# A change to a kernel

A Trainium2 kernel in Tile for eight cores. Each change is traced through the code before it is run; then its result is given, and at the end why.

## The reference

~~~python
import numpy as np
import jax
import jax.numpy as jnp
def _softmax(x, axis=-1):
    return jax.nn.softmax(x, axis=axis)
def _gelu(x):
    return jax.nn.gelu(x, approximate=True)
def _silu(x):
    return jax.nn.silu(x)
def _sigmoid(x):
    return jax.nn.sigmoid(x)
def _layernorm(x, axis=-1, eps=1e-05):
    m = jnp.mean(x, axis=axis, keepdims=True)
    v = jnp.var(x, axis=axis, keepdims=True)
    return (x - m) / jnp.sqrt(v + eps)
def _scatter_add(tgt, idx, src, axis=0):
    return tgt.at[idx].add(src)
def _segment_sum(src, seg, n):
    return jax.ops.segment_sum(src, seg, n)
kernel_name = 'mk_seq_preln_d1_jaxref_r8_d914cf'
def setup_float32(seed: int=0):
    np.random.seed(seed)
    _w = jnp.asarray
    def _L0_attn_setup():
        import jax, jax.numpy as jnp
        import numpy as np
        N_HEADS = 16
        HEAD_DIM = 64
        DIM = 128
        BATCH = 2
        SEQ = 256
        key = jax.random.key(0)
        ks = jax.random.split(key, 6)
        hd = N_HEADS * HEAD_DIM
        scale_in = 1.0 / np.sqrt(DIM)
        scale_out = 1.0 / np.sqrt(hd)
        return {'x': jax.random.normal(ks[0], (BATCH, SEQ, DIM), dtype=jnp.float32), 'Wq': jax.random.normal(ks[1], (DIM, hd), dtype=jnp.float32) * scale_in, 'Wk': jax.random.normal(ks[2], (DIM, hd), dtype=jnp.float32) * scale_in, 'Wv': jax.random.normal(ks[3], (DIM, hd), dtype=jnp.float32) * scale_in, 'Wo': jax.random.normal(ks[4], (hd, DIM), dtype=jnp.float32) * scale_out, 'bo': jnp.zeros((DIM,), dtype=jnp.float32)}
    _L0_attn_in = _L0_attn_setup()
    def _L0_ffn_setup():
        import jax, jax.numpy as jnp
        import numpy as np
        NUM_EXPERTS = 160
        TOP_K = 8
        ROUTED_SCALE = 2.5
        HIDDEN = 128
        INTER = 64
        key = jax.random.key(0)
        ks = jax.random.split(key, 7)
        B, S = (1, 256)
        return {'hidden_states': jax.random.normal(ks[0], (B, S, HIDDEN), dtype=jnp.float32), 'router_w': jax.random.normal(ks[1], (NUM_EXPERTS, HIDDEN), dtype=jnp.float32) * 0.02, 'expert_bias': jnp.zeros((NUM_EXPERTS,), dtype=jnp.float32), 'w_gate': jax.random.normal(ks[2], (NUM_EXPERTS, INTER, HIDDEN), dtype=jnp.float32) * 0.02, 'w_down': jax.random.normal(ks[3], (NUM_EXPERTS, HIDDEN, INTER), dtype=jnp.float32) * 0.02, 'w_gate_shared': jax.random.normal(ks[4], (INTER, HIDDEN), dtype=jnp.float32) * 0.02, 'w_down_shared': jax.random.normal(ks[5], (HIDDEN, INTER), dtype=jnp.float32) * 0.02}
    _L0_ffn_in = _L0_ffn_setup()
    _d = {'L0_attn_x': _L0_attn_in['x'], 'L0_attn_Wq': _L0_attn_in['Wq'], 'L0_attn_Wk': _L0_attn_in['Wk'], 'L0_attn_Wv': _L0_attn_in['Wv'], 'L0_attn_Wo': _L0_attn_in['Wo'], 'L0_attn_bo': _L0_attn_in['bo'], 'L0_ffn_router_w': _L0_ffn_in['router_w'], 'L0_ffn_expert_bias': _L0_ffn_in['expert_bias'], 'L0_ffn_w_gate': _L0_ffn_in['w_gate'], 'L0_ffn_w_down': _L0_ffn_in['w_down'], 'L0_ffn_w_gate_shared': _L0_ffn_in['w_gate_shared'], 'L0_ffn_w_down_shared': _L0_ffn_in['w_down_shared']}
    _x0 = _d['L0_attn_x']
    _d['L0_attn_x'] = jax.random.normal(jax.random.fold_in(jax.random.key(0), 1), (16, 256, 128), dtype=_x0.dtype)
    del _x0
    return _d
def reference_float32(L0_attn_x, L0_attn_Wq, L0_attn_Wk, L0_attn_Wv, L0_attn_Wo, L0_attn_bo, L0_ffn_router_w, L0_ffn_expert_bias, L0_ffn_w_gate, L0_ffn_w_down, L0_ffn_w_gate_shared, L0_ffn_w_down_shared):
    def _L0_attn_ref(x, Wq, Wk, Wv, Wo, bo):
        import jax, jax.numpy as jnp
        import numpy as np
        N_HEADS = 16
        HEAD_DIM = 64
        DIM = 128
        BATCH = 2
        SEQ = 256
        b, s, _ = x.shape
        q = (x @ Wq).reshape(b, s, N_HEADS, HEAD_DIM)
        k = (x @ Wk).reshape(b, s, N_HEADS, HEAD_DIM)
        v = (x @ Wv).reshape(b, s, N_HEADS, HEAD_DIM)
        dot = jnp.einsum('bihd,bkhd->bhik', q, k)
        w = jax.nn.softmax(dot / jnp.sqrt(jnp.float32(HEAD_DIM)), axis=-1)
        a = jnp.einsum('bhij,bjhd->bihd', w, v)
        a = a.reshape(b, s, N_HEADS * HEAD_DIM)
        return a @ Wo + bo
    def _L0_ffn_ref(hidden_states, router_w, expert_bias, w_gate, w_down, w_gate_shared, w_down_shared):
        import jax, jax.numpy as jnp
        import numpy as np
        NUM_EXPERTS = 160
        TOP_K = 8
        ROUTED_SCALE = 2.5
        HIDDEN = 128
        INTER = 64
        B, S, H = hidden_states.shape
        x = hidden_states.reshape(-1, H)
        T = x.shape[0]
        logits = x @ router_w.T + expert_bias[None, :]
        probs = jax.nn.sigmoid(logits)
        top_w, top_idx = jax.lax.top_k(probs, TOP_K)
        top_w = top_w / (jnp.sum(top_w, axis=-1, keepdims=True) + 1e-09)
        top_w = top_w * ROUTED_SCALE
        combine = jnp.zeros((T, NUM_EXPERTS), dtype=x.dtype)
        combine = combine.at[jnp.arange(T)[:, None], top_idx].set(top_w)
        h1 = jax.nn.silu(jnp.einsum('th,eih->eti', x, w_gate))
        h1w = h1 * combine.T[:, :, None]
        routed = jnp.einsum('eti,ehi->th', h1w, w_down)
        shared = jax.nn.silu(x @ w_gate_shared.T) @ w_down_shared.T
        return (routed + shared).reshape(B, S, H)
    x = L0_attn_x
    x = x + _L0_attn_ref(_layernorm(x, axis=-1), L0_attn_Wq, L0_attn_Wk, L0_attn_Wv, L0_attn_Wo, L0_attn_bo)
    x = x + _L0_ffn_ref(_layernorm(x, axis=-1), L0_ffn_router_w, L0_ffn_expert_bias, L0_ffn_w_gate, L0_ffn_w_down, L0_ffn_w_gate_shared, L0_ffn_w_down_shared)
    return x
_drawn_inputs = setup_float32
def setup_float32(seed=0):
    import zlib
    import numpy as np
    out = dict(_drawn_inputs(seed))
    spreads = {'L0_attn_bo': (0.0, 0.1), 'L0_ffn_expert_bias': (0.0, 0.578)}
    factors = {'L0_ffn_router_w': 3.685,
     'L0_ffn_w_gate': 3.522,
     'L0_ffn_w_down': 3.508,
     'L0_ffn_w_gate_shared': 3.117,
     'L0_ffn_w_down_shared': 3.07}
    for name, (base, spread) in spreads.items():
        noise = np.random.default_rng([zlib.crc32(name.encode()), seed]).standard_normal(out[name].shape)
        drawn = base * np.exp(spread * noise) if base else spread * noise
        out[name] = jnp.asarray(drawn.astype(out[name].dtype))
    for name, factor in factors.items():
        out[name] = (out[name] * factor).astype(out[name].dtype)
    return out
def setup_inputs():
    return {k: jnp.asarray(v).astype(jnp.bfloat16) for k, v in setup_float32(0).items()}
def reference(**inputs):
    out = reference_float32(**{k: v.astype(jnp.float32) for k, v in inputs.items()})
    return jax.tree.map(lambda v: v.astype(jnp.bfloat16), out)
~~~

## The kernel

This version passes the check below.

~~~python
import re
import concourse.bass as bass
from concourse import mybir
from concourse.masks import make_identity
BF = mybir.dt.bfloat16
F32 = mybir.dt.float32
ACTF = mybir.ActivationFunctionType
ALU = mybir.AluOpType
AX = mybir.AxisListType
ORDER = """
xT0 xTc0 xT1 q02 xTc1 k00 q02e k03 k10 k00e k03e q01 k10e k01 q01e q03 k01e q00 q03e k02 A1 k02e q00e v10 A3 E1 v10e v01 k13 wg1 v01e E3 q11
A7 k13e wg0 wg1e q11e A4 v00 E7 wg0e wd1 wd0 v00e E4 k12 A2 wd0e B1 E2 wd1e A6 B4 N1 q12 E6 N4 A0 q13 q12e v31 E0 A5 k12e v11 q13e v31e B0
v11e A14 N0 v20 E5 v30 v20e B3 B2 v30e N3 B6 A15 E14 N2 sw N6 T0 E15 swc A11 B7 T0e E11 B5 k11 N7 O0 k11e v21 A10 X0 v21e A13 N5 q10 E10 B11
La0 T1 N11 E13 B14 A9 q10e B10 E9 Lb0 A12 T1e R0 E12 Rc0 A8 N14 L0 O1 Lg0 E8 N10 B9 G0 Ka0 Th0 B12 Pb0 N9 G1 U0 Kb0 B8 X1 B13 N12 C0 La1 S10
N13 Ss0 gt0 G2 U1 C0e S20 B15 N8 U2 G3 N15 T2 U3 Lb1 gs0 G4 T2e R1 T3 U4 Rc1 G5 Sx0 T3e L1 S11 G6 U5 Lg1 O3 Ka1 U6 O2 M0 G7 FLa X3 Ss1 X2
Th1 M1 G8 Pb1 U7 S21 La2 D0 Sx1 D1 U8 M2 G9 La3 gt1 D2 U9 Kb1 gs1 G10 M3 C1 U10 G11 Lb3 C1e D3 U11 M4 G12 Lb2 R3 D4 M5 U12 G13 Rc3 M6 L3 R2
G14 U13 Rc2 M7 L2 D5 U14 Lg2 D6 Lg3 M8 D7 Th2 Th3 Ka2 D8 Pb3 Pb2 M9 S13 gt2 G15 Ss3 gs2 G16 U15 M10 D9 Ka3 S12 U16 S23 D10 Sx3 G17 M11 Ss2
gt3 G18 Kb3 U17 FLb M12 S22 C3 gs3 FLc U18 D11 C3e G19 M13 G20 U19 F0 D12 M14 D13 U20 Sx2 M15 G21 D14 Kb2 U21 M16 C2 M17 D15 C2e G22 D16 M18
U22 G23 M19 D17 U23 G24 D18 U24 G25 D19 U25 G26 F1 M20 U26 G27 D20 M21 U27 G28 M22 D21 U28 G29 M23 D22 U29 M24 G30 D23 M25 U30 G31 M26 D24
U31 G32 M27 D25 U32 G33 M28 D26 U33 G34 M29 D27 U34 G35 M30 D28 U35 D29 M31 G36 F2 M32 G37 U36 D30 D31 U37 M33 D32 M34 D33 M35 G38 G39 M36
U38 D34 D35 U39 M37 D36 M38 D37 M39 D38 D39 F3
"""
ENG = dict(p.split(":") for p in """
q00e:D k00e:A q01e:D k01e:A q02e:A k02e:A q03e:D k03e:D v00e:D v01e:D v10e:D v11e:A q10e:D k10e:A q11e:D k11e:D q12e:D k12e:D q13e:A k13e:D
v20e:D v21e:A v30e:A v31e:D wg0e:D wd0e:D wg1e:A wd1e:D T0e:D C0e:D T1e:D C1e:D T2e:D C2e:D T3e:D C3e:D
""".split())
MESH = ("core_a", "core_b", "hbm")
def input_shard_spec():
    return {
        "L0_attn_x": (MESH, None, None),
        "L0_ffn_w_gate": (MESH, None, None),
        "L0_ffn_w_down": (MESH, None, None),
    }
def kernel(tc, ins, outs):
    nc = tc.nc
    x_in = ins["L0_attn_x"]
    out = outs[0]
    NT, NB, H, D, E, NP = 4, 2, 16, 64, 160, 8
    groups = [list(range(8))]
    from contextlib import ExitStack
    ctx = ExitStack()
    with ctx:
        const = ctx.enter_context(tc.tile_pool(name="const", bufs=1))
        work = ctx.enter_context(tc.tile_pool(name="work", bufs=2))
        pexp = ctx.enter_context(tc.tile_pool(name="pexp", bufs=5))
        cbp = ctx.enter_context(tc.tile_pool(name="cbp", bufs=12))
        moe = ctx.enter_context(tc.tile_pool(name="moe", bufs=3))
        dram = ctx.enter_context(tc.tile_pool(name="dram", bufs=1, space=bass.MemoryType.DRAM))
        ps2 = ctx.enter_context(tc.tile_pool(name="ps2", bufs=2, space=bass.MemoryType.PSUM))
        ps1 = ctx.enter_context(tc.tile_pool(name="ps1", bufs=4, space=bass.MemoryType.PSUM))
        x_sb = const.tile([128, NT, 128], BF, name="x_sb")
        nc.sync.dma_start(
            out=x_sb[:].rearrange("p (b t) d -> p b (t d)", b=2), in_=x_in[:, :, :].rearrange("b (p t) d -> p b (t d)", t=2)
        )
        wq = const.tile([128, 1024], BF, name="wq")
        wk = const.tile([128, 1024], BF, name="wk")
        wv = const.tile([128, 1024], BF, name="wv")
        nc.scalar.dma_start(out=wq[:], in_=ins["L0_attn_Wq"][:, :])
        nc.sync.dma_start(out=wk[:], in_=ins["L0_attn_Wk"][:, :])
        nc.scalar.dma_start(out=wv[:], in_=ins["L0_attn_Wv"][:, :])
        wg_n = const.tile([128, 10, 128], BF, name="wg_n")
        nc.sync.dma_start(out=wg_n[:], in_=ins["L0_ffn_w_gate"][:, :, :].rearrange("e i h -> (e i) h").rearrange("(p f) h -> p f h", f=10))
        wd_n = const.tile([128, 20, 64], BF, name="wd_n")
        nc.sync.dma_start(out=wd_n[:], in_=ins["L0_ffn_w_down"][:, :, :].rearrange("e h i -> h e i"))
        bo_b = const.tile([128, 128], BF, name="bo_b")
        nc.sync.dma_start(out=bo_b[:], in_=ins["L0_attn_bo"][:].partition_broadcast(128))
        rw_a = const.tile([128, 128], BF, name="rw_a")
        rw_b = const.tile([32, 128], BF, name="rw_b")
        nc.sync.dma_start(out=rw_a[:], in_=ins["L0_ffn_router_w"][0:128, :])
        nc.sync.dma_start(out=rw_b[:], in_=ins["L0_ffn_router_w"][128:160, :])
        wo = const.tile([128, 8, 128], BF, name="wo")
        nc.sync.dma_start(out=wo[:], in_=ins["L0_attn_Wo"][:, :].rearrange("(k p) d -> p k d", p=128))
        wgs = const.tile([64, 128], BF, name="wgs")
        wds = const.tile([128, 64], BF, name="wds")
        nc.sync.dma_start(out=wgs[:], in_=ins["L0_ffn_w_gate_shared"][:, :])
        nc.sync.dma_start(out=wds[:], in_=ins["L0_ffn_w_down_shared"][:, :])
        eb_b = const.tile([128, E], BF, name="eb_b")
        nc.sync.dma_start(out=eb_b[:], in_=ins["L0_ffn_expert_bias"][:].partition_broadcast(128))
        ident = const.tile([128, 128], BF, name="ident")
        make_identity(nc, ident[:])
        mhalf = const.tile([128, NT], F32, name="mhalf")
        warm = const.tile([128, 512], BF, name="warm")
        va = [[const.tile([128, 8, 65], BF, name=f"va{t}{h}") for h in range(2)] for t in range(NT)]
        wgsT = const.tile([128, 128], BF, name="wgsT")
        wdsT = const.tile([128, 128], BF, name="wdsT")
        xn = const.tile([128, NT, 128], BF, name="xn")
        xnT = [const.tile([128, 256], BF, name=f"xnT{b}") for b in range(NB)]
        wmine = [const.tile([128, 10, 128], BF, name=f"wmine{h}") for h in range(2)]
        wallg = const.tile([128, 8, 1280], BF, name="wallg")
        walld = const.tile([128, 8, 1280], BF, name="walld")
        qT = [[const.tile([128, 2, 256], BF, name=f"qT{b}{h}") for h in range(4)] for b in range(NB)]
        kT = [[const.tile([128, 2, 256], BF, name=f"kT{b}{h}") for h in range(4)] for b in range(NB)]
        xb = [const.tile([128, 128], F32, name=f"xb{g}") for g in range(NT)]
        rwT = const.tile([128, E], BF, name="rwT")
        x1 = [const.tile([128, 128], F32, name=f"x1{g}") for g in range(NT)]
        gs = [const.tile([128, 1], F32, name=f"gs{g}") for g in range(NT)]
        x2T = [const.tile([128, 128], BF, name=f"x2T{g}") for g in range(NT)]
        rcs = const.tile([128, NT, H], F32, name="rcs")
        ob = [const.tile([128, 2, 128], BF, name=f"ob{b}") for b in range(NB)]
        oall = [const.tile([128, 8, 256], BF, name=f"oall{b}") for b in range(NB)]
        cbq = []
        ones = const.tile([128, 1], BF, name="ones")
        good = const.tile([128, 2], BF, name="good")
        goods = const.tile([128, 8, 2], BF, name="goods")
        flag = const.tile([1, 1], mybir.dt.int32, name="flag")
        st = {}
        def ln_stats(src, n):
            stt = work.tile([128, n, 6], F32, name="ln_st", tag="ln_st")
            mv = work.tile([128, n, 2], F32, name="ln_mv", tag="ln_mv")
            for i in range(n):
                nc.vector.bn_stats(out=stt[:, i, :], in_=src[:, i, :])
            for i in range(n):
                nc.vector.bn_aggr(out=mv[:, i, :], in_=stt[:, i, :])
            ve = work.tile([128, n], F32, name="ln_ve", tag="ln_ve")
            nc.vector.tensor_scalar_add(ve[:], mv[:, :, 1], 1e-5)
            rs = work.tile([128, n], F32, name="ln_rs", tag="ln_rs")
            nc.gpsimd.tensor_tensor(out=rs[:], in0=ve[:], in1=mhalf[:, 0:n], op=ALU.pow)
            return mv, rs
        def ln_apply(src, dst, n, mv, rs, eng=nc.vector):
            for i in range(n):
                eng.tensor_scalar(
                    out=dst[:, i, :],
                    in0=src[:, i, :],
                    scalar1=mv[:, i, 0:1],
                    scalar2=rs[:, i : i + 1],
                    op0=ALU.subtract,
                    op1=ALU.mult,
                )
        def evac(n, dst, src):
            if ENG[n] == "A":
                nc.scalar.copy(dst, src)
            else:
                nc.vector.tensor_copy(dst, src)
        def xT(b):
            pt = st["xT", b] = ps1.tile([128, 256], BF, name="pt", tag="one")
            for i in range(2):
                nc.tensor.transpose(pt[:, i * 128 : (i + 1) * 128], xn[:, 2 * b + i, :], ident[:])
        def xTc(b):
            nc.vector.tensor_copy(xnT[b][:], st.pop(("xT", b))[:])
        def q(b, u, w=wq, key="q"):
            ps = st[key, b, u] = ps1.tile([128, 2, 256], F32, name="qk", tag="one")
            for j in range(2):
                p = 2 * u + j
                nc.tensor.matmul(ps[:, j, :], lhsT=w[:, p * 128 : (p + 1) * 128], rhs=xnT[b][:], start=True, stop=True)
        def k(b, u):
            q(b, u, wk, "k")
        def qe(b, u):
            evac(f"q{b}{u}e", qT[b][u][:], st.pop(("q", b, u))[:])
        def ke(b, u):
            evac(f"k{b}{u}e", kT[b][u][:], st.pop(("k", b, u))[:])
        def v(t, h):
            ps = st["v", t, h] = ps1.tile([128, 512], F32, name="vv", tag="one")
            tt = t % 2 * 128
            nc.tensor.matmul(ps[:], lhsT=xnT[t // 2][:, tt : tt + 128], rhs=wv[:, h * 512 : (h + 1) * 512], start=True, stop=True)
        def ve(t, h):
            evac(f"v{t}{h}e", va[t][h][:, :, 0:64], st.pop(("v", t, h))[:].rearrange("p (h d) -> p h d", d=64))
        def wg(h):
            pw = st["wg", h] = ps1.tile([128, 5, 128], BF, name="pw", tag="one")
            for i in range(5):
                nc.tensor.transpose(pw[:, i, :], wg_n[:, 5 * h + i, :], ident[:])
        def wd(h):
            pw = st["wd", h] = ps1.tile([128, 5, 128], BF, name="pw", tag="one")
            for i in range(5):
                t = 5 * h + i
                nc.tensor.transpose(pw[:, i, :], wd_n[:, 2 * t : 2 * t + 2, :].rearrange("p a i -> p (a i)"), ident[:])
        def wge(h):
            view = wmine[0][:].rearrange("p k f -> p (k f)").rearrange("p (q f) -> p f q", f=10)
            evac(f"wg{h}e", view[:, 5 * h : 5 * h + 5, :], st.pop(("wg", h))[:])
            gather("g")
        def wde(h):
            evac(f"wd{h}e", wmine[1][:, 5 * h : 5 * h + 5, :], st.pop(("wd", h))[:])
            gather("d")
        def gather(which):
            st["n", which] = st.get(("n", which), 0) + 1
            for i, (w, dst) in enumerate((("g", wallg), ("d", walld))):
                if st.get(("n", w)) == 2 and (w == "g" or st.get(("n", "g")) == 3):
                    st["n", w] = 3
                    with tc.collective(replica_groups=groups, shared_outs=[dst[:]], sems=1) as cc:
                        (recv,) = cc.sems
                        inc = cc.remote_dma_broadcast_einops(
                            dst[:], wmine[i][:].rearrange("p k f -> p (k f)"), remote_sem=recv, repeat="R p f -> S p R f"
                        )
                        cc.wait_inc(recv, inc, acquire=[dst[:]])
        def sw():
            pr = ps1.tile([128, E], BF, name="pr", tag="one")
            nc.tensor.transpose(pr[:, 0:128], rw_a[:], ident[:])
            nc.tensor.transpose(pr[:, 128:160], rw_b[:], ident[0:32, 0:32])
            pg = ps1.tile([128, 2, 128], BF, name="pg", tag="one")
            nc.tensor.transpose(pg[:, 0, 0:64], wgs[:], ident[0:64, 0:64])
            nc.tensor.transpose(pg[0:64, 1, :], wds[:], ident[:])
            st["sw"] = pr, pg
        def swc():
            pr, pg = st.pop("sw")
            nc.vector.tensor_copy(rwT[:], pr[:])
            nc.vector.tensor_copy(wgsT[:, 0:64], pg[:, 0, 0:64])
            nc.vector.tensor_copy(wdsT[0:64, :], pg[0:64, 1, :])
        def A(n):
            g, u = divmod(n, 4)
            b, it = divmod(g, 2)
            ps = st["A", n] = ps2.tile([128, 2, 512], F32, name="s_ji", tag="two")
            for pp in range(2):
                for jt in range(2):
                    for o in range(2):
                        r = slice(64 * o, 64 * o + 64)
                        c0 = (2 * pp + jt) * 128
                        nc.tensor.matmul(
                            ps[:, o, c0 : c0 + 128],
                            lhsT=kT[b][u][r, pp, jt * 128 : jt * 128 + 128],
                            rhs=qT[b][u][r, pp, it * 128 : it * 128 + 128],
                            start=True,
                            stop=True,
                        )
        def E_(n):
            e = st["E", n] = pexp.tile([128, 2, 512], BF, name="pT", tag="pT")
            nc.scalar.activation(e[:], st.pop(("A", n))[:], ACTF.Exp, scale=0.125)
        def B(n):
            g, u = divmod(n, 4)
            b, it = divmod(g, 2)
            e = st.pop(("E", n))
            po = st["B", n] = ps1.tile([128, 4, 65], F32, name="po", tag="one")
            for c in range(4):
                pp, o = divmod(c, 2)
                h = 4 * u + c
                for jt in range(2):
                    c0 = (2 * pp + jt) * 128
                    nc.tensor.matmul(
                        po[:, c, :],
                        lhsT=e[:, o, c0 : c0 + 128],
                        rhs=va[2 * b + jt][h // 8][:, h % 8, :],
                        start=(jt == 0),
                        stop=(jt == 1),
                    )
        def N(n):
            g, u = divmod(n, 4)
            if ("at", g) not in st:
                st["at", g] = work.tile([128, 1024], BF, name="a_sb", tag="a_sb", bufs=4)
            po = st.pop(("B", n))
            rc = rcs[:, g, 4 * u : 4 * u + 4].unsqueeze(2)
            nc.vector.reciprocal(rc, po[:, :, 64:65])
            nc.vector.tensor_tensor(
                out=st["at", g][:, u * 256 : (u + 1) * 256].rearrange("p (c d) -> p c d", d=64),
                in0=po[:, :, 0:64],
                in1=rc.to_broadcast([128, 4, 64]),
                op=ALU.mult,
            )
        def T(g):
            pa = st["T", g] = ps1.tile([128, 8, 128], BF, name="pa", tag="one")
            at = st.pop(("at", g))
            for i in range(8):
                nc.tensor.transpose(pa[:, i, :], at[:, i * 128 : (i + 1) * 128], ident[:])
        def Te(g):
            st["aT", g] = work.tile([128, 8, 128], BF, name="aT", tag="aT")
            evac(f"T{g}e", st["aT", g][:], st.pop(("T", g))[:])
        def O(g):
            aT = st.pop(("aT", g))
            pw_ = st["O", g] = ps1.tile([128, 128], F32, name="pwo", tag="one")
            for i in range(8):
                nc.tensor.matmul(pw_[:], lhsT=aT[:, i, :], rhs=wo[:, i, :], start=(i == 0), stop=(i == 7))
        def X(g):
            nc.vector.tensor_tensor(out=x1[g][:], in0=st.pop(("O", g))[:], in1=xb[g][:], op=ALU.add)
        def La(g):
            st["ln", g] = ln_stats(x1[g][:].unsqueeze(1), 1)
        def Lb(g):
            x2 = st["x2", g] = work.tile([128, 1, 128], BF, name="x2", tag="x2")
            ln_apply(x1[g][:].unsqueeze(1), x2, 1, *st.pop(("ln", g)))
        def R(g):
            pt = st["R", g] = ps1.tile([128, 128], BF, name="pt2", tag="one")
            nc.tensor.transpose(pt[:], st.pop(("x2", g))[:, 0, :], ident[:])
        def Rc(g):
            nc.vector.tensor_copy(x2T[g][:], st.pop(("R", g))[:])
        def L(g):
            pl = st["L", g] = ps1.tile([128, E], F32, name="pl", tag="one")
            nc.tensor.matmul(pl[:], lhsT=x2T[g][:], rhs=rwT[:], start=True, stop=True)
        def Lg(g):
            lg = st["lg", g] = work.tile([128, E], F32, name="lg", tag="lg")
            nc.vector.tensor_tensor(out=lg[:], in0=st.pop(("L", g))[:], in1=eb_b[:], op=ALU.add)
        def Th(g):
            th = st["th", g] = work.tile([128, E], F32, name="th", tag="th")
            nc.scalar.activation(th[:], st["lg", g][:], ACTF.Tanh, scale=0.5)
        def Pb(g):
            pb = st["pb", g] = work.tile([128, E], F32, name="pb", tag="pb")
            nc.scalar.activation(pb[:], st.pop(("th", g))[:], ACTF.Copy, scale=0.5, bias=0.5)
        def Ka(g):
            lg = st["lg", g]
            t8 = st["t8", g] = work.tile([128, 8], F32, name="t8", tag="t8")
            nc.vector.max(out=t8[:], in_=lg[:])
            rep = st["rep", g] = work.tile([128, E], F32, name="rep", tag="rep")
            nc.vector.match_replace(out=rep[:], in_to_replace=t8[:], in_values=lg[:], imm_value=-3.0e38)
        def Kb(g):
            cw = st["cw", g] = work.tile([128, 8, 20], BF, name="cw", tag="cw")
            rep, pb = st.pop(("rep", g)), st.pop(("pb", g))
            for a in range(2):
                nc.vector.scalar_tensor_tensor(
                    out=cw[:].rearrange("p k (q a) -> p q k a", a=2)[:, :, :, a],
                    in0=rep[:].rearrange("p (q k a) -> p q k a", k=8, a=2)[:, :, :, a],
                    scalar=-2.9e38,
                    in1=pb[:].rearrange("p (q k a) -> p q k a", k=8, a=2)[:, :, :, a],
                    op0=ALU.is_lt,
                    op1=ALU.mult,
                )
        def gt(g):
            t = st["gt", g] = work.tile([128, 8], F32, name="gtt", tag="gtt")
            nc.scalar.activation(t[:], st["t8", g][:], ACTF.Tanh, scale=0.5)
        def gs_(g):
            t = st.pop(("gt", g))
            nc.vector.tensor_scalar(out=t[:], in0=t[:], scalar1=0.5, scalar2=0.5, op0=ALU.mult, op1=ALU.add)
            nc.vector.tensor_reduce(out=gs[g][:], in_=t[:], op=ALU.add, axis=AX.X)
            nc.vector.tensor_scalar(out=gs[g][:], in0=gs[g][:], scalar1=1e-9, scalar2=0.4, op0=ALU.add, op1=ALU.mult)
            nc.vector.reciprocal(gs[g][:], gs[g][:])
        def C(g):
            cw = st.pop(("cw", g))
            pc = st["C", g] = ps1.tile([20, 8, 128], BF, name="pc", tag="one")
            for i in range(8):
                nc.tensor.transpose(pc[:, i, :], cw[:, i, :], ident[:])
        def Ce(g):
            crow = work.tile([20, 8, 128], BF, name="crow", tag="crow")
            evac(f"C{g}e", crow[:], st.pop(("C", g))[:])
            st["crow", g] = crow
            spread()
        def spread():
            while len(cbq) < 40 and ("crow", len(cbq) // 10) in st and len(cbq) - pos["m"] < 12:
                crow, qq = st["crow", len(cbq) // 10], len(cbq) % 10
                cbt = cbp.tile([128, 8, 128], BF, name="cbt", tag="cbt")
                src = crow[2 * qq : 2 * qq + 2, :, :].rearrange("a k t -> a (k t)").unsqueeze(1).to_broadcast([2, 64, 1024])
                nc.sync.dma_start(out=cbt[:].rearrange("p k t -> p (k t)"), in_=src)
                cbq.append(cbt)
        def S1(g):
            z = st["S1", g] = ps1.tile([128, 128], F32, name="zs", tag="one")
            nc.tensor.matmul(z[:], lhsT=wgsT[:], rhs=x2T[g][:], start=True, stop=True)
        def Ss(g):
            s = st["ss", g] = moe.tile([128, 128], BF, name="ss", tag="ss", bufs=2)
            nc.scalar.activation(s[:], st.pop(("S1", g))[:], ACTF.Silu)
        def S2(g):
            ph = st["S2", g] = ps1.tile([128, 128], F32, name="ph", tag="one")
            nc.tensor.matmul(ph[:], lhsT=st.pop(("ss", g))[:], rhs=wdsT[:], start=True, stop=True)
        def Sx(g):
            nc.vector.tensor_tensor(out=x1[g][:], in0=st.pop(("S2", g))[:], in1=x1[g][:], op=ALU.add)
        def G(i):
            g, c = divmod(i, 10)
            z = st["z", i] = ps2.tile([128, 8, 128], F32, name="z", tag="two")
            for j in range(8):
                r, kk = divmod(8 * c + j, 10)
                nc.tensor.matmul(z[:, j, :], lhsT=wallg[:, r, kk * 128 : (kk + 1) * 128], rhs=x2T[g][:], start=True, stop=True)
        def U(i):
            s = st["s", i] = moe.tile([128, 8, 128], BF, name="s", tag="s", bufs=12)
            nc.scalar.activation(s[:], st.pop(("z", i))[:], ACTF.Silu)
        def M(i):
            hw = st["hw", i] = moe.tile([128, 8, 128], BF, name="hw", tag="hw")
            nc.vector.tensor_tensor(out=hw[:], in0=st.pop(("s", i))[:], in1=cbq[i][:], op=ALU.mult)
            pos["m"] = i + 1
            spread()
        def D_(i):
            g, c = divmod(i, 10)
            if c == 0:
                st["acc", g] = ps1.tile([128, 128], F32, name="acc", tag="one")
            hw = st.pop(("hw", i))
            for j in range(8):
                r, kk = divmod(8 * c + j, 10)
                nc.tensor.matmul(
                    st["acc", g][:],
                    lhsT=hw[:, j, :],
                    rhs=walld[:, r, kk * 128 : (kk + 1) * 128],
                    start=(c == 0 and j == 0),
                    stop=(c == 9 and j == 7),
                )
        def F(g):
            b, it = divmod(g, 2)
            nc.vector.scalar_tensor_tensor(
                out=ob[b][:, it, :], in0=st.pop(("acc", g))[:], scalar=gs[g][:], in1=x1[g][:], op0=ALU.mult, op1=ALU.add
            )
            if it == 0:
                return
            with tc.collective(replica_groups=groups, shared_outs=[oall[b][:]], sems=1) as cc:
                (recv,) = cc.sems
                inc = cc.remote_dma_broadcast_einops(
                    oall[b][:], ob[b][:].rearrange("p a f -> p (a f)"), remote_sem=recv, repeat="R p f -> S p R f"
                )
                cc.wait_inc(recv, inc, acquire=[oall[b][:]])
            dst = out[:, :, :].rearrange("(r b) (p t) d -> b p r (t d)", b=2, t=2)[b]
            nc.sync.dma_start(out=dst, in_=oall[b][:])
        def FLa():
            mm = work.tile([128, 2], F32, name="mm", tag="mm")
            flat = rcs[:].rearrange("p g h -> p (g h)")
            nc.vector.tensor_reduce(out=mm[:, 0:1], in_=flat, op=ALU.max, axis=AX.X)
            nc.vector.tensor_reduce(out=mm[:, 1:2], in_=flat, op=ALU.min, axis=AX.X)
            nc.vector.tensor_scalar(out=mm[:, 0:1], in0=mm[:, 0:1], scalar1=2.0**40, scalar2=None, op0=ALU.is_le)
            nc.vector.scalar_tensor_tensor(
                out=good[:, 0:1], in0=mm[:, 1:2], scalar=2.0**-60, in1=mm[:, 0:1], op0=ALU.is_ge, op1=ALU.mult
            )
            with tc.collective(replica_groups=groups, shared_outs=[goods[:]], sems=1) as cc:
                (recv,) = cc.sems
                inc = cc.remote_dma_broadcast_einops(goods[:], good[:], remote_sem=recv, repeat="R p f -> S p R f")
                cc.wait_inc(recv, inc, acquire=[goods[:]])
        def FLb():
            pf = st["FL"] = ps1.tile([1, 16], F32, name="pf", tag="one")
            nc.tensor.matmul(pf[:], lhsT=ones[:, 0:1], rhs=goods[:].rearrange("p r f -> p (r f)"), start=True, stop=True)
        def FLc():
            cnt = work.tile([1, 1], F32, name="cnt", tag="cnt")
            nc.vector.tensor_reduce(out=cnt[:], in_=st.pop("FL")[:], op=ALU.add, axis=AX.X)
            nc.vector.tensor_scalar(out=flag[:], in0=cnt[:], scalar1=1023.5, scalar2=None, op0=ALU.is_lt)
        def safe_attention(g):
            b, it = divmod(g, 2)
            at = st["at", g] = work.tile([128, 1024], BF, name="a_sb", tag="a_sb", bufs=4)
            for p in range(8):
                ps = ps1.tile([128, 2, 256], F32, name="s_ij", tag="one")
                for o in range(2):
                    r = slice(64 * o, 64 * o + 64)
                    nc.tensor.matmul(
                        ps[:, o, :],
                        lhsT=qT[b][p // 2][r, p % 2, it * 128 : it * 128 + 128],
                        rhs=kT[b][p // 2][r, p % 2, :],
                        start=True,
                        stop=True,
                    )
                mx = work.tile([128, 2], F32, name="mx", tag="mx")
                nc.vector.tensor_reduce(out=mx[:], in_=ps[:], op=ALU.max, axis=AX.X)
                nc.vector.tensor_scalar_mul(mx[:], mx[:], -0.125)
                e = pexp.tile([128, 2, 512], BF, name="pT", tag="pT")
                for o in range(2):
                    nc.scalar.activation(e[:, o, 0:256], ps[:, o, :], ACTF.Exp, scale=0.125, bias=mx[:, o : o + 1])
                pe = ps1.tile([128, 4, 128], BF, name="pe", tag="one")
                for o in range(2):
                    for jt in range(2):
                        nc.tensor.transpose(pe[:, 2 * o + jt, :], e[:, o, jt * 128 : jt * 128 + 128], ident[:])
                eT = pexp.tile([128, 2, 512], BF, name="pT", tag="pT")
                nc.vector.tensor_copy(eT[:, 0, :], pe[:].rearrange("p a t -> p (a t)"))
                po = ps1.tile([128, 2, 65], F32, name="po", tag="one")
                for o in range(2):
                    h = 2 * p + o
                    for jt in range(2):
                        c0 = (2 * o + jt) * 128
                        nc.tensor.matmul(
                            po[:, o, :],
                            lhsT=eT[:, 0, c0 : c0 + 128],
                            rhs=va[2 * b + jt][h // 8][:, h % 8, :],
                            start=(jt == 0),
                            stop=(jt == 1),
                        )
                rc = work.tile([128, 2, 1], F32, name="rc", tag="rc")
                nc.vector.reciprocal(rc[:], po[:, :, 64:65])
                nc.vector.tensor_tensor(
                    out=at[:, p * 128 : (p + 1) * 128].rearrange("p (c d) -> p c d", d=64),
                    in0=po[:, :, 0:64],
                    in1=rc[:].to_broadcast([128, 2, 64]),
                    op=ALU.mult,
                )
        def redo():
            for key in [kk for kk in st if isinstance(kk, tuple) and kk[0] == "crow"]:
                st.pop(key)
            cbq.clear()
            pos["m"] = 0
            for g in range(NT):
                safe_attention(g)
                for name in "T Te O X La Lb R Rc L Lg Th Pb Ka Kb C Ce S1 Ss S2 Sx gt gs".split():
                    stage[name](g)
                for i in range(10 * g, 10 * g + 10):
                    for name in "GUMD":
                        stage[name](i)
                F(g)
        pos = {"m": 0}
        stage = {
            "xT": xT, "xTc": xTc, "q": q, "k": k, "v": v, "qe": qe, "ke": ke, "ve": ve, "wg": wg, "wd": wd, "wge": wge, "wde": wde,
            "sw": sw, "swc": swc, "A": A, "E": E_, "B": B, "N": N, "T": T, "Te": Te, "O": O, "X": X, "La": La, "Lb": Lb, "R": R,
            "Rc": Rc, "L": L, "Lg": Lg, "Th": Th, "Pb": Pb, "Ka": Ka, "Kb": Kb, "gt": gt, "gs": gs_, "C": C, "Ce": Ce, "S1": S1,
            "Ss": Ss, "S2": S2, "Sx": Sx, "G": G, "U": U, "M": M, "D": D_, "F": F,
        }
        stage |= {"FLa": FLa, "FLb": FLb, "FLc": FLc}
        def run(name):
            m = re.fullmatch(r"(S[12]|[A-Za-z]+)(\d*)(e?)", name)
            fn, num, tail = m.groups()
            args = [int(c) for c in num] if fn in ("q", "k", "v") else [int(num)] if num else []
            stage[fn + tail](*args)
        EN = mybir.EngineType
        with tc.manual_schedule(engines={EN.PE, EN.Activation, EN.DVE}):
            V, S = nc.vector.tensor_copy, nc.scalar.copy
            nc.vector.memset(mhalf[:], -0.5)
            nc.vector.memset(ones[:], 1.0)
            nc.vector.memset(good[:], 0.0)
            nc.vector.memset(warm[:], 0.0)
            for t in range(NT):
                for h in range(2):
                    nc.vector.memset(va[t][h][:, :, 64:65], 1.0)
            nc.vector.memset(wgsT[:], 0.0)
            nc.vector.memset(wdsT[:], 0.0)
            pwarm = ps2.tile([128, 2, 512], F32, name="pwarm", tag="two")
            for i in range(9):
                nc.tensor.matmul(pwarm[:, 0, :], lhsT=warm[:, 0:128], rhs=warm[:], start=True, stop=True)
            ln = [ln_stats(x_sb[:, 2 * b : 2 * b + 2, :], 2) for b in range(2)]
            for b in range(2):
                ln_apply(x_sb[:, 2 * b : 2 * b + 2, :], xn[:, 2 * b : 2 * b + 2, :], 2, *ln[b])
            for i in range(NT):
                nc.gpsimd.tensor_tensor(out=xb[i][:], in0=x_sb[:, i, :], in1=bo_b[:], op=ALU.add)
            for name in ORDER.split():
                run(name)
            bad = nc.values_load(flag[0:1, 0:1], min_val=0, max_val=1)
            with tc.If(bad > 0):
                redo()
~~~

## The check

Each version is built for the chip and then run in the instruction-level simulator with its race detector on. The run must end, and the outputs must be finite and agree with the reference within bounds. A version can fail by a data race, a semaphore race, a deadlock, NaN or inf, wrong values, a read of memory that it has not written, or a refusal by the build. The simulator fills memory that was never written with NaN and refuses most reads of bytes that still belong to an earlier tile. Tile gives a tile its slot at its first write; tiles of one tag take their slots in the order in which the code first writes them, while other ready work may be reordered; a deadlock over slots is found when the kernel is built.

## Change 1, to the kernel above

~~~diff
--- before.py
+++ after.py
@@ -24,6 +24,7 @@
 q00e:D k00e:A q01e:D k01e:A q02e:A k02e:A q03e:D k03e:D v00e:D v01e:D v10e:D v11e:A q10e:D k10e:A q11e:D k11e:D q12e:D k12e:D q13e:A k13e:D
 v20e:D v21e:A v30e:A v31e:D wg0e:D wd0e:D wg1e:A wd1e:D T0e:D C0e:D T1e:D C1e:D T2e:D C2e:D T3e:D C3e:D
 """.split())
+SHIFT = 40.0
 MESH = ("core_a", "core_b", "hbm")
 def input_shard_spec():
     return {
@@ -102,7 +103,9 @@
         ones = const.tile([128, 1], BF, name="ones")
         good = const.tile([128, 2], BF, name="good")
         goods = const.tile([128, 8, 2], BF, name="goods")
+        shift = const.tile([128, 1], F32, name="shift")
         flag = const.tile([1, 1], mybir.dt.int32, name="flag")
+        DQ = [nc.sync]
         st = {}
         def ln_stats(src, n):
             stt = work.tile([128, n, 6], F32, name="ln_st", tag="ln_st")
@@ -212,7 +215,7 @@
                         )
         def E_(n):
             e = st["E", n] = pexp.tile([128, 2, 512], BF, name="pT", tag="pT")
-            nc.scalar.activation(e[:], st.pop(("A", n))[:], ACTF.Exp, scale=0.125)
+            nc.scalar.activation(e[:], st.pop(("A", n))[:], ACTF.Exp, scale=0.125, bias=shift[:])
         def B(n):
             g, u = divmod(n, 4)
             b, it = divmod(g, 2)
@@ -322,7 +325,7 @@
                 crow, qq = st["crow", len(cbq) // 10], len(cbq) % 10
                 cbt = cbp.tile([128, 8, 128], BF, name="cbt", tag="cbt")
                 src = crow[2 * qq : 2 * qq + 2, :, :].rearrange("a k t -> a (k t)").unsqueeze(1).to_broadcast([2, 64, 1024])
-                nc.sync.dma_start(out=cbt[:].rearrange("p k t -> p (k t)"), in_=src)
+                DQ[-1].dma_start(out=cbt[:].rearrange("p k t -> p (k t)"), in_=src)
                 cbq.append(cbt)
         def S1(g):
             z = st["S1", g] = ps1.tile([128, 128], F32, name="zs", tag="one")
@@ -377,15 +380,15 @@
                 )
                 cc.wait_inc(recv, inc, acquire=[oall[b][:]])
             dst = out[:, :, :].rearrange("(r b) (p t) d -> b p r (t d)", b=2, t=2)[b]
-            nc.sync.dma_start(out=dst, in_=oall[b][:])
+            DQ[-1].dma_start(out=dst, in_=oall[b][:])
         def FLa():
             mm = work.tile([128, 2], F32, name="mm", tag="mm")
             flat = rcs[:].rearrange("p g h -> p (g h)")
             nc.vector.tensor_reduce(out=mm[:, 0:1], in_=flat, op=ALU.max, axis=AX.X)
             nc.vector.tensor_reduce(out=mm[:, 1:2], in_=flat, op=ALU.min, axis=AX.X)
-            nc.vector.tensor_scalar(out=mm[:, 0:1], in0=mm[:, 0:1], scalar1=2.0**40, scalar2=None, op0=ALU.is_le)
+            nc.vector.tensor_scalar(out=mm[:, 0:1], in0=mm[:, 0:1], scalar1=2.0**90, scalar2=None, op0=ALU.is_le)
             nc.vector.scalar_tensor_tensor(
-                out=good[:, 0:1], in0=mm[:, 1:2], scalar=2.0**-60, in1=mm[:, 0:1], op0=ALU.is_ge, op1=ALU.mult
+                out=good[:, 0:1], in0=mm[:, 1:2], scalar=2.0**-100, in1=mm[:, 0:1], op0=ALU.is_ge, op1=ALU.mult
             )
             with tc.collective(replica_groups=groups, shared_outs=[goods[:]], sems=1) as cc:
                 (recv,) = cc.sems
@@ -402,22 +405,22 @@
             b, it = divmod(g, 2)
             at = st["at", g] = work.tile([128, 1024], BF, name="a_sb", tag="a_sb", bufs=4)
             for p in range(8):
-                ps = ps1.tile([128, 2, 256], F32, name="s_ij", tag="one")
+                ps = ps2.tile([128, 2, 512], F32, name="s_ij", tag="two")
                 for o in range(2):
                     r = slice(64 * o, 64 * o + 64)
                     nc.tensor.matmul(
-                        ps[:, o, :],
+                        ps[:, o, 0:256],
                         lhsT=qT[b][p // 2][r, p % 2, it * 128 : it * 128 + 128],
                         rhs=kT[b][p // 2][r, p % 2, :],
                         start=True,
                         stop=True,
                     )
                 mx = work.tile([128, 2], F32, name="mx", tag="mx")
-                nc.vector.tensor_reduce(out=mx[:], in_=ps[:], op=ALU.max, axis=AX.X)
+                nc.vector.tensor_reduce(out=mx[:], in_=ps[:, :, 0:256], op=ALU.max, axis=AX.X)
                 nc.vector.tensor_scalar_mul(mx[:], mx[:], -0.125)
                 e = pexp.tile([128, 2, 512], BF, name="pT", tag="pT")
                 for o in range(2):
-                    nc.scalar.activation(e[:, o, 0:256], ps[:, o, :], ACTF.Exp, scale=0.125, bias=mx[:, o : o + 1])
+                    nc.scalar.activation(e[:, o, 0:256], ps[:, o, 0:256], ACTF.Exp, scale=0.125, bias=mx[:, o : o + 1])
                 pe = ps1.tile([128, 4, 128], BF, name="pe", tag="one")
                 for o in range(2):
                     for jt in range(2):
@@ -448,6 +451,7 @@
             for key in [kk for kk in st if isinstance(kk, tuple) and kk[0] == "crow"]:
                 st.pop(key)
             cbq.clear()
+            DQ.append(nc.gpsimd)
             pos["m"] = 0
             for g in range(NT):
                 safe_attention(g)
@@ -475,6 +479,7 @@
             V, S = nc.vector.tensor_copy, nc.scalar.copy
             nc.vector.memset(mhalf[:], -0.5)
             nc.vector.memset(ones[:], 1.0)
+            nc.vector.memset(shift[:], -SHIFT)
             nc.vector.memset(good[:], 0.0)
             nc.vector.memset(warm[:], 0.0)
             for t in range(NT):
~~~

### Trace

1. The hunks in diff order.
 - `SHIFT = 40.0`: a Python constant.
 - `shift`: new const tile [128,1] F32. `DQ = [nc.sync]`: a Python list.
 - `E_`: the Exp gains `bias=shift[:]`; it reads PSUM tag "two" and writes `pT`.
 - `spread` and `F`: the issuer becomes `DQ[-1]`, for `cbt` loads and stores to `out`.
 - `FLa`: limits 2^40 and 2^-60 become 2^90 and 2^-100.
 - `safe_attention`: `ps` moves from tag "one", [128,2,256], to tag "two", [128,2,512], using columns 0:256 of each half.
 - `redo`: `DQ.append(nc.gpsimd)`.
 - Prologue: `nc.vector.memset(shift[:], -SHIFT)`.

2. Is `shift` written before its first read? The memset stands in the prologue right after `ones`, ahead of `for name in ORDER.split()`. The first reader is E1 on ScalarE. VectorE and ScalarE are different engines, so an edge is needed. Both accesses name the same tile, so the dependency tracking gives the RAW wait, and no later line writes `shift`. All 128 partitions are written, with 4 bytes each. The neighbours of the memset on VectorE are memsets of other tiles, so nothing there consumes it. Closed by the memset line.

3. Is the operand legal? The Trainium skill states that ACTIVATE computes func(scale * in + bias) and takes bias as a [128,1] per-partition pointer. `shift[:]` is [128,1] F32 in SBUF, while `scale=0.125` stays immediate. The input spans 2×512 fp32, two banks, as before. The cost is about 93 ns more per Exp, with no new wait except the one on the memset. Legal.

4. Does the shift alter the softmax? `e` becomes exp(0.125·s)·e^-40 for every key, and the factor cancels in numerator and denominator. The denominator comes from column 64 of `va`, which the prologue sets to 1.0 and `ve` leaves alone, since it writes 0:64. The same `e` feeds both sums, so the cancellation is exact apart from rounding.

5. Do the numbers stay in range? The inputs are layer-normed and Wq, Wk are scaled by 1/sqrt(128), so q and k are near unit variance and 0.125·s is near N(0,1). Shifted exponents lie near -46 to -34. e^-40 is about 4.2e-18 and e^-46 about 1e-20; bf16 has the exponent range of fp32, with normals down to 1.2e-38, so nothing flushes and relative rounding is unchanged. The row sum is about 256·1.65·4.2e-18, near 1.8e-15. Its reciprocal is near 5.6e14, about 2^49. The product in `N` returns to order 1. No inf, no zero divisor.

6. Does the guard still hold? With 2^49 the old limit 2^40 would have failed every row; the new line tests `scalar1=2.0**90` with `is_le`, so mm[:,0] becomes 1. The minimum is also near 2^49, and `is_ge` against 2^-100 gives 1, so `good[:,0]` is 1. The second column of `good` is 0 from its memset. `FLb` sums 128 partitions by 8 cores: 8 columns of 128 and 8 of 0, so `cnt` is 1024. `is_lt` 1023.5 yields flag 0. The reciprocals would have to move by 41 powers of two to trip it. All N precede FLa in ORDER: N15 appears well before `FLa`, so every entry of `rcs` is written. The `If` body is therefore built but not entered.

7. The main path with `DQ[-1]`: could the append in `redo` change issuers there? `redo()` is called after the whole ORDER loop has traced. Until then the list is `[nc.sync]`, so all 40 `cbt` loads and both `out` stores are issued exactly as before. Closed by the call order.

8. Does the body of the `If` build? PSUM: `ps2` has 2 slots of 4 KiB, four banks; `ps1` has 4 slots of one bank; eight in all. `s_ij` at 2×512×4 = 4096 bytes matches the tag's size, so the total is unchanged. Each matmul writes `ps[:, o, 0:256]`, 1 KiB in one bank.

9. Can slots of "two" lock up? For p=0 and p=1 the two slots fill; p=2's first matmul needs the two Exp reads of p=0. Those depend on `mx` of p=0, traced earlier on VectorE and ScalarE. At p=7 the same holds. Later `G` writes `z` in the same tag in code order, freed by `U`. The main path's last `z`, G39, is read by U39 earlier. No cycle. Tag "one" loses a user, and `acc` is freed by `F` before the next group's attention.

10. Banks in that block: o=0 uses rows 0:64 and o=1 rows 64:128, two row tiles. Previously both wrote one 2 KiB bank; now half o occupies its own bank, so the skill's warning about row tiles sharing a bank does not arise here. The `tensor_reduce` reads only 0:256, so the unwritten columns 256:512 are never read; so does the Exp. The reduce and the Exp are ordered through `mx`.

11. Are DMAs on GpSimd legal there? `crow` and `cbt` are SBUF, `oall` SBUF to `out` DRAM; neither casts nor transposes, and the source only repeats, which the skill allows. The `out` store has 128×8 runs of 512 bytes, far from a descriptor limit. The second store to `out` follows the earlier one on another queue; the same DRAM tensor's WAW must be waited on, and the block does not run anyway. How the builder places GpSimd DMAs inside the `If` is not in the printed lines.

12. Space: `shift` adds one small tile; growth is negligible.

13. Weighing: no fault was found. The riskiest new access is the Exp's read of `shift` with its effect on `rcs`; it is closed by `nc.vector.memset(shift[:], -SHIFT)` together with `scalar1=2.0**90`. What remains is a build objection to the GpSimd queue in the `If`. The forecast is a pass.

Verdict before the run: it passes the check (chance of passing: 86 in 100).

### Result

The version passed the check.

## Why change 1 passed

A near version produced NaN or inf:

~~~text
concourse.bass_interp.WorkerFailure: Worker process crashed during simulation: 1 (exit code 1), 3 (exit code 1), 4 (exit code 1), 5 (exit code 1), 6 (exit code 1), 7 (exit code 1), 8 (exit code 1)
Worker 1 raised bass_rust.NonfiniteError: dt.float32@s_ji_305_set:[[1024, 128], [1, 1024]]_acted has 59998 nonfinite elements, 45.77484130859375%
(The other workers' errors are in this exception's `raised`, and on stderr.)
~~~

From that version to this one (the hunks that bear on the fault; 6 others are left out):

~~~diff
--- before.py
+++ after.py
@@ -25,4 +25,5 @@
 v20e:D v21e:A v30e:A v31e:D wg0e:D wd0e:D wg1e:A wd1e:D T0e:D C0e:D T1e:D C1e:D T2e:D C2e:D T3e:D C3e:D
 """.split())
+SHIFT = 40.0
 MESH = ("core_a", "core_b", "hbm")
 def input_shard_spec():
@@ -103,5 +104,7 @@
         good = const.tile([128, 2], BF, name="good")
         goods = const.tile([128, 8, 2], BF, name="goods")
+        shift = const.tile([128, 1], F32, name="shift")
         flag = const.tile([1, 1], mybir.dt.int32, name="flag")
+        DQ = [nc.sync]
         st = {}
         def ln_stats(src, n):
@@ -213,5 +216,5 @@
         def E_(n):
             e = st["E", n] = pexp.tile([128, 2, 512], BF, name="pT", tag="pT")
-            nc.scalar.activation(e[:], st.pop(("A", n))[:], ACTF.Exp, scale=100.0)
+            nc.scalar.activation(e[:], st.pop(("A", n))[:], ACTF.Exp, scale=0.125, bias=shift[:])
         def B(n):
             g, u = divmod(n, 4)
@@ -384,7 +387,7 @@
             nc.vector.tensor_reduce(out=mm[:, 0:1], in_=flat, op=ALU.max, axis=AX.X)
             nc.vector.tensor_reduce(out=mm[:, 1:2], in_=flat, op=ALU.min, axis=AX.X)
-            nc.vector.tensor_scalar(out=mm[:, 0:1], in0=mm[:, 0:1], scalar1=2.0**40, scalar2=None, op0=ALU.is_le)
+            nc.vector.tensor_scalar(out=mm[:, 0:1], in0=mm[:, 0:1], scalar1=2.0**90, scalar2=None, op0=ALU.is_le)
             nc.vector.scalar_tensor_tensor(
-                out=good[:, 0:1], in0=mm[:, 1:2], scalar=2.0**-60, in1=mm[:, 0:1], op0=ALU.is_ge, op1=ALU.mult
+                out=good[:, 0:1], in0=mm[:, 1:2], scalar=2.0**-100, in1=mm[:, 0:1], op0=ALU.is_ge, op1=ALU.mult
             )
             with tc.collective(replica_groups=groups, shared_outs=[goods[:]], sems=1) as cc:
~~~

The easiest place to break is the exponent's range. In `E_` the near version has `scale=100.0`; this version has `scale=0.125, bias=shift[:]`. By the code, q and k are projections of layer-normed rows, so a 64-term dot has a spread near 8. Times 0.125 that is near 1, and minus 40 the exponents stay around -46 to -34, inside the normal range of fp32 and bf16. Times 100 it is in the hundreds, and about half the scores are positive, most of them past the point near 88.7 where fp32 exp overflows. The message fits: the `_acted` value of an `s_ji` tile is nonfinite in 59998 elements, 45.77% of 128 × 1024.

The bias holds because `nc.vector.memset(shift[:], -SHIFT)` writes all 128 partitions under the name that ScalarE reads, and Tile orders the pair. The factor e^-40 cancels, since column 64 of `va` is summed with the same `e`.

The reciprocals then sit near 2^49. `scalar1=2.0**90` admits them where 2^40 would have set the flag on every core and run `redo`. The near run stops in the Exp, before that limit is tested.

On a chip. No chip run of this version is shown, and a pass in the simulator leaves that open.

The trace in hindsight. The forecast was right. Steps 4 to 6 decided it: the shift cancels, the exponents stay in range and the widened limits admit 2^49.

Step 10 holds for `s_ij`: at [128,2,256] fp32 both halves filled one 2 KiB bank, and at [128,2,512] each half has its own. The matmuls into `po` and the transposes into `pe` use all 128 rows, so they form no row tiles.

The pass settles the doubt about the build accepting GpSimd DMAs inside the `If`; the body of `redo` was built, and by the flag's arithmetic not run.

To carry over. When a constant bias is put into a softmax's Exp, recompute the range of the exponent, the row sum and its reciprocal, and check every threshold that reads that reciprocal, besides the write of the bias tile.
